# A change to a kernel

A Trainium2 kernel in raw Bass. Each change is traced through the code before it is run; then its result is given, and at the end why.

## The inputs

From the reference program:

~~~python
kernel_name = 'mk_seq_preln_d1_jaxref_r8_9956cf'
_drawn_inputs = setup_inputs
def setup_inputs(seed: int=0):
    np.random.seed(seed)
    _w = jnp.asarray
    def _L0_attn_setup():
        import jax, jax.numpy as jnp
        import numpy as np
        NUM_HEADS = 16
        EPS = 1e-06
        def _split_heads(t, h):
            b, s, d = t.shape
            return t.reshape(b, s, h, d // h).transpose(0, 2, 1, 3)
        key = jax.random.key(seed)
        ks = jax.random.split(key, 6)
        b, s, d = (4, 512, 128)
        scale = 1.0 / np.sqrt(d)
        return {'x': jax.random.normal(ks[0], (b, s, d), dtype=jnp.float32), 'wq': jax.random.normal(ks[1], (d, d), dtype=jnp.float32) * scale, 'wk': jax.random.normal(ks[2], (d, d), dtype=jnp.float32) * scale, 'wv': jax.random.normal(ks[3], (d, d), dtype=jnp.float32) * scale, 'wo': jax.random.normal(ks[4], (d, d), dtype=jnp.float32) * scale, 'bo': jnp.zeros((d,), dtype=jnp.float32)}
    _L0_attn_in = _L0_attn_setup()
    def _L0_ffn_setup():
        import jax, jax.numpy as jnp
        import numpy as np
        D_MODEL = 128
        N_EXPERTS = 16
        TOP_K = 2
        EXPERT_DIM = 128
        SHARED_DIM = 256
        B, T = (2, 128)
        key = jax.random.key(seed)
        ks = jax.random.split(key, 7)
        std = 0.02
        return {'x': jax.random.normal(ks[0], (B, T, D_MODEL), dtype=jnp.float32), 'router_w': jax.random.normal(ks[1], (N_EXPERTS, D_MODEL), dtype=jnp.float32) * std, 'gate_up_w': jax.random.normal(ks[2], (N_EXPERTS, D_MODEL, 2 * EXPERT_DIM), dtype=jnp.float32) * std, 'down_w': jax.random.normal(ks[3], (N_EXPERTS, EXPERT_DIM, D_MODEL), dtype=jnp.float32) * std, 'shared_gate_w': jax.random.normal(ks[4], (SHARED_DIM, D_MODEL), dtype=jnp.float32) * std, 'shared_up_w': jax.random.normal(ks[5], (SHARED_DIM, D_MODEL), dtype=jnp.float32) * std, 'shared_down_w': jax.random.normal(ks[6], (D_MODEL, SHARED_DIM), dtype=jnp.float32) * std}
    _L0_ffn_in = _L0_ffn_setup()
    _d = {'L0_attn_x': _L0_attn_in['x'], 'L0_attn_wq': _L0_attn_in['wq'], 'L0_attn_wk': _L0_attn_in['wk'], 'L0_attn_wv': _L0_attn_in['wv'], 'L0_attn_wo': _L0_attn_in['wo'], 'L0_attn_bo': _L0_attn_in['bo'], 'L0_ffn_router_w': _L0_ffn_in['router_w'], 'L0_ffn_gate_up_w': _L0_ffn_in['gate_up_w'], 'L0_ffn_down_w': _L0_ffn_in['down_w'], 'L0_ffn_shared_gate_w': _L0_ffn_in['shared_gate_w'], 'L0_ffn_shared_up_w': _L0_ffn_in['shared_up_w'], 'L0_ffn_shared_down_w': _L0_ffn_in['shared_down_w']}
    _x0 = _d['L0_attn_x']
    _d['L0_attn_x'] = jax.random.normal(jax.random.fold_in(jax.random.key(seed), 1), (16, 256, 128), dtype=_x0.dtype)
    del _x0
    return _d
def setup_inputs(seed=0):
    import zlib
    import numpy as np
    out = dict(_drawn_inputs(seed))
    spreads = {'L0_attn_bo': (0.0, 0.1)}
    factors = {'L0_attn_wq': 3.425,
     'L0_ffn_router_w': 8.0,
     'L0_ffn_gate_up_w': 8.0,
     'L0_ffn_down_w': 8.0,
     'L0_ffn_shared_gate_w': 6.899,
     'L0_ffn_shared_up_w': 6.837,
     'L0_ffn_shared_down_w': 6.81}
    for name, (base, spread) in spreads.items():
        noise = np.random.default_rng([zlib.crc32(name.encode()), seed]).standard_normal(out[name].shape)
        drawn = base * np.exp(spread * noise) if base else spread * noise
        out[name] = jnp.asarray(drawn.astype(out[name].dtype))
    for name, factor in factors.items():
        out[name] = (out[name] * factor).astype(out[name].dtype)
    return out
~~~

## The kernel

This version passes the check below. Parts that the changes do not touch are left out, as marked.

~~~python
import concourse.bass as bass
from concourse import mybir
from contextlib import ExitStack
P = 128
D = 128
HEADS = 16
HD = D // HEADS
BATCHES, SEQ = 16, 256
TOKENS = BATCHES * SEQ
EXPERTS, TOP_K = 16, 2
EXP_DIM = 128
SHARED = 256
LN_EPS, ATT_EPS = 1e-5, 1e-6
QUAD = 4
QTOK = QUAD * P
NQ = TOKENS // QTOK
# ... lines 17 to 44 stand in the diff
F_SG = EXPERTS * F_EXP
F_SU = F_SG + SHARED
# ... lines 47 to 53 stand in the diff
    x_v = x.rearrange("(q b p j) c -> q p b (j c)", b=SPQ, p=P, j=2)
    out_v = out.rearrange("(q b p j) c -> q p b (j c)", b=SPQ, p=P, j=2)
    with ExitStack() as ctx:
        def sb(name, shape, dt=F32):
            return ctx.enter_context(nc.sbuf_tensor(name, shape, dt))
        def pb(name, shape):
            return ctx.enter_context(nc.psum_tensor(name, shape, F32))
        def sem(name):
            return ctx.enter_context(nc.semaphore(name))
        routed = nc.dram_tensor("routed", ((EXPERTS + 1) * REGION, ROW), F32, kind="Internal").ap()
        results = nc.dram_tensor("results", (PAIRS, D), F32, kind="Internal").ap()
        res_v = results.rearrange("(q b p j k) c -> q p b (j k c)", b=SPQ, p=P, j=2, k=TOP_K)
        X = sb("X", [P, NQ * QTOK])
        X1 = sb("X1", [P, NQ * QTOK])
        ZT = sb("ZT", [P, NQ * QTOK])
        WA = sb("WA", [P, W_ALL])
        WF = sb("WF", [P, F_ALL])
        CN = sb("CN", [P, C_ALL])
        TOK = sb("TOK", [P, NQ * QUAD * TOP_K], U32)
# ... lines 73 to 75 left out
        ones = sb("ones", [P, P], BF16)
        tri = sb("tri", [P, P], BF16)
        eps = sb("eps", [P, 1])
        ident = CN[:, C_IDENT:C_IDENT + P]
# ... lines 80 to 82 left out
        ZB = sb("ZB", [P, NQ * QUAD * TOP_K * ROW])
        Z = ZB[:, :].rearrange("p (q t k r) -> p q t k r", q=NQ, t=QUAD, k=TOP_K)
# ... lines 85 to 88 left out
        rq = sb("rq", [P, QTOK])
        eq = sb("eq", [P, QTOK])
# ... lines 91 to 104 left out
        top_i = sb("top_i", [P, QUAD, 8], U32)
# ... lines 106 to 108 left out
        chosen_all = sb("chosen_all", [P, EXPERTS], BF16)
        slot = sb("slot", [P, QUAD, EXPERTS])
        slot_k = sb("slot_k", [P, QUAD, TOP_K, EXPERTS])
# ... lines 112 to 135 stand in the diff
        pKV = pb("pKV", [P, 2, 256])
        pN = pb("pN", [P, QUAD, 256])
        pZ = pb("pZ", [P, 512])
        pO = pN[:, 0:2, :].rearrange("p a c -> p (a c)")
# ... lines 140 to 146 stand in the diff
        pSU = [pN[:, 0:2, :].rearrange("p a c -> p (a c)"), pN[:, 2:4, :].rearrange("p a c -> p (a c)")]
        pSD = pAT[:, 0:2 * D]
# ... lines 149 to 155 stand in the diff
        c_ln, c_y, c_n1, c_n2 = sem("c_ln"), sem("c_y"), sem("c_n1"), sem("c_n2")
        a_T, a_xT, a_q, a_kv = sem("a_T"), sem("a_xT"), sem("a_q"), sem("a_kv")
        a_rk, a_ek, a_rq, a_eq, a_v = sem("a_rk"), sem("a_ek"), sem("a_rq"), sem("a_eq"), sem("a_v")
        a_kf, a_qf = sem("a_kf"), sem("a_qf")
        b_kv, b_mask, b_num = sem("b_kv"), sem("b_mask"), sem("b_num")
        b_den, b_rden, b_att = sem("b_den"), sem("b_rden"), sem("b_att")
        b_T, b_aT, b_wo = sem("b_T"), sem("b_aT"), sem("b_wo")
        c_x1, c_stats, c_aggr, c_rstd = sem("c_x1"), sem("c_stats"), sem("c_aggr"), sem("c_rstd")
        c_z, c_zdup, c_T, c_zT = sem("c_z"), sem("c_zdup"), sem("c_T"), sem("c_zT")
        c_lg, c_top, c_idx = sem("c_lg"), sem("c_top"), sem("c_idx")
        c_oh, c_ch, c_rank, c_chq, c_cha = sem("c_oh"), sem("c_ch"), sem("c_rank"), sem("c_chq"), sem("c_cha")
# ... lines 167 to 179 stand in the diff
        def wait(eng, semaphore, count):
            if not isinstance(count, int) or count > 0:
                eng.wait_ge(semaphore, count)
        def quad(t, q):
            return t[:, bass.ds(q * QTOK, QTOK)]
# ... lines 185 to 187 left out
            return q if q < 2 else q // 2 + 1
        def wait_apart(eng, semaphore, count):
            eng.wait_ge(semaphore, count)
# ... lines 191 to 204 stand in the diff
            for q in range(NQ):
                sp.dma_start(quad(X, q).rearrange("p (b f) -> p b f", b=SPQ), x_v[q]).then_inc(s_x[q], 16)
# ... lines 207 to 234 stand in the diff
        def _(pool):
            for q in range(NQ):
                pool.wait_ge(c_rows, q + 1)
                pool.wait_ge(c_pay, q + 1)
                wait_apart(pool, c_zdup, q + 1)
                for t in range(QUAD):
                    for k in range(TOP_K):
# ... lines 242 to 257 stand in the diff
            act.dma_start(WA[:, :], w_att).then_inc(s_wa, 16)
            act.dma_start(TOK[:, :], tokid).then_inc(s_tok, 16)
            def rstd(mv, rs, aggr, ln, y, q, tiles=range(QUAD)):
# ... lines 261 to 264 left out
                nc.scalar.activation(rs[:, 1, t], rs[:, 0, t], ACT.Exp, scale=-0.5).then_inc(y, 1)
            act.preload_act_table_set("natural_log_exp_and_others")
            def norm1(q):
                act.wait_ge(a_shift, unit_of(q) + 1)
                wait(act, a_T, q - 1)
                for t in range(QUAD):
                    i = nc.scalar.activation(XN[:, q % 2, t, :], X[:, bass.ds(q * QTOK + t * D, D)], ACT.Identity,
                                             bias=a_rs[:, 5, bass.ds(q * QUAD + t, 1)],
                                             scale=a_rs[:, 4, bass.ds(q * QUAD + t, 1)])
                i.then_inc(a_norm, 1)
            def tokens_t(q):
                act.wait_ge(a_T, q + 1)
                wait(act, a_q, q - 1)
                nc.scalar.copy(XNT[:, q % 2, :], pT[:, :]).then_inc(a_xT, 1)
            def step(s):
                this, att_, last, coming = has(s, 0), has(s, 1), has(s, 2), has(s, -1)
# ... lines 281 to 284 left out
                if this:
                    act.wait_ge(a_kv, s + 1)
                    nc.scalar.activation(rk[:, :, :], pKVN[:, :, 0:D], ACT.Relu, scale=-1.0).then_inc(a_rk, 1)
                    wait(act, b_kv, s - 1)
                    nc.scalar.copy(V[:, s % 2, :, 0:D], pKVN[:, :, D:2 * D]).then_inc(a_v, 1)
                    act.wait_ge(a_rk, s + 1)
                    wait(act, a_kf, s)
                    nc.scalar.activation(ek[:, :, :], rk[:, :, :], ACT.Exp, scale=-1.0).then_inc(a_ek, 1)
                    act.wait_ge(a_q, s + 1)
                    nc.scalar.activation(rq[:, :], pQ[:, :], ACT.Relu, scale=-1.0).then_inc(a_rq, 1)
                if last:
                    act.wait_ge(c_T, s - 1)
                    nc.scalar.copy(quad(ZT, s - 2), pZ[:, :]).then_inc(c_zT, 1)
                if this:
                    act.wait_ge(a_rq, s + 1)
                    wait(act, a_qf, s)
                    nc.scalar.activation(eq[:, :], rq[:, :], ACT.Exp, scale=-1.0).then_inc(a_eq, 1)
# ... lines 302 to 306 left out
                if att_:
                    q = s - 1
                    act.wait_ge(b_T, q + 1)
                    wait(act, b_wo, q)
                    nc.scalar.copy(attT[:, :], pAT).then_inc(b_aT, 1)
                if last:
                    q = s - 2
# ... lines 314 to 319 stand in the diff
                    tokens_t(s + 1)
            rstd(a_mv, a_rs, a_aggr, a_ln, a_y, 0, unit(0))
            norm1(0)
# ... lines 323 to 360 stand in the diff
                act.wait_ge(c_out, q + 1)
                act.dma_start(out_v[q], quad(X1, q).rearrange("p (b f) -> p b f", b=SPQ)).then_inc(s_out, 16)
            act.wait_ge(s_out, 16 * NQ)
        @block.vector
# ... lines 365 to 376 stand in the diff
                i.then_inc(stats, 1)
            def bn_aggr(stat, mv, stats, aggr, q, tiles=range(QUAD)):
# ... lines 379 to 382 left out
            def newton1(mv, rs, y, n1, q, tiles=range(QUAD)):
                t = slice(tiles.start, tiles.stop)
                dve.wait_ge(y, q + 1)
                nc.vector.scalar_tensor_tensor(rs[:, 2, t], mv[:, t, 1], LN_EPS, rs[:, 1, t], ALU.add, ALU.mult).then_inc(n1, 1)
            def newton2(rs, n1, n2, q, tiles=range(QUAD)):
                t = slice(tiles.start, tiles.stop)
                dve.wait_ge(n1, q + 1)
                nc.vector.scalar_tensor_tensor(rs[:, 3, t], rs[:, 2, t], -0.5, rs[:, 1, t], ALU.mult, ALU.mult).then_inc(n2, 1)
            def newton3(rs, n2, rstd, q, tiles=range(QUAD)):
                t = slice(tiles.start, tiles.stop)
                dve.wait_ge(n2, q + 1)
                nc.vector.scalar_tensor_tensor(rs[:, 4, t], rs[:, 3, t], 1.5, rs[:, 1, t], ALU.add, ALU.mult).then_inc(rstd, 1)
            def shift1(u):
                t = slice(unit(u).start, unit(u).stop)
                dve.wait_ge(a_rstd, u + 1)
                nc.vector.scalar_tensor_tensor(a_rs[:, 5, t], a_mv[:, t, 0], -1.0, a_rs[:, 4, t], ALU.mult, ALU.mult).then_inc(a_shift, 1)
            def residual(q):
                dve.wait_ge(b_wo, q + 1)
                nc.vector.tensor_tensor(quad(X1, q), pO, quad(X, q), ALU.add).then_inc(c_x1, 1)
# ... lines 402 to 407 left out
            def mask(q):
                dve.wait_ge(b_kv, q + 1)
                wait(dve, b_num, q)
# ... lines 411 to 413 left out
                nc.vector.tensor_tensor(
                    KV[:, :, D:RK], pKV[:, :, D:D + 1].to_broadcast([P, SPQ, HEADS]),
                    CN[:, C_MASK + D:C_MASK + RK].unsqueeze(1).to_broadcast([P, SPQ, HEADS]),
                    ALU.mult).then_inc(b_mask, 1)
            def attend1(q):
                dve.wait_ge(b_num, q + 1)
                nc.vector.tensor_scalar(den[:, :, :], pN[:, :, D:RK], ATT_EPS, None, ALU.add).then_inc(b_den, 1)
                dve.wait_ge(b_den, q + 1)
                nc.vector.reciprocal(rden[:, :, :], den[:, :, :]).then_inc(b_rden, 1)
            def attend2(q):
                dve.wait_ge(b_rden, q + 1)
                wait(dve, b_T, q)
                nc.vector.tensor_tensor(
                    att[:, :, :].rearrange("p t (h d) -> p t h d", d=HD),
                    pN[:, :, 0:D].rearrange("p t (h d) -> p t h d", d=HD),
                    rden[:, :, :].unsqueeze(3).to_broadcast([P, QUAD, HEADS, HD]), ALU.mult).then_inc(b_att, 1)
# ... lines 430 to 490 left out
            def step(s):
                this, att_, last, tail = has(s, 0), has(s, 1), has(s, 2), has(s, 3)
# ... lines 493 to 525 left out
                if last:
                    route(s - 2)
            def bias_parts():
                dve.wait_ge(s_bo, 16)
                with nc.allow_low_precision("three bfloat16 parts that add up to the float32 number"):
                    nc.vector.tensor_copy(bo_part[0][:, :], bo_row[:, :]).then_inc(s_parts, 1)
                    dve.wait_ge(s_parts, 1)
                    nc.vector.tensor_tensor(bo_rest[:, 0, :], bo_row[:, :], bo_part[0][:, :], ALU.subtract).then_inc(s_parts, 1)
                    dve.wait_ge(s_parts, 2)
                    nc.vector.tensor_copy(bo_part[1][:, :], bo_rest[:, 0, :]).then_inc(s_parts, 1)
                    dve.wait_ge(s_parts, 3)
                    nc.vector.tensor_tensor(bo_rest[:, 1, :], bo_rest[:, 0, :], bo_part[1][:, :], ALU.subtract).then_inc(s_parts, 1)
                    dve.wait_ge(s_parts, 4)
                    nc.vector.tensor_copy(bo_part[2][:, :], bo_rest[:, 1, :]).then_inc(s_parts, 1)
            statistics(0)
            dve.wait_ge(s_cn, 16)
            nc.vector.tensor_copy(tri[:, :], CN[:, C_TRI:C_TRI + P]).then_inc(s_tri, 1)
            newton(0)
            bias_parts()
# ... lines 545 to 564 stand in the diff
                nc.vector.tensor_tensor(sh_h[:, :], pSU[pair], sh_s[:, :], ALU.mult).then_inc(h_h, 1)
            def shared_add(i):
                dve.wait_ge(h_d, i + 1)
# ... lines 568 to 608 stand in the diff
                        shared_h(it + (AHEAD - 1))
                    if j == 9:
# ... lines 611 to 624 stand in the diff
                x1 = quad(X1, q).rearrange("p (t c) -> p t c", t=QUAD)
                nc.vector.tensor_tensor(x1, x1, y_of[:, q, :, 0, :], ALU.add).then_inc(c_sum, 1)
                dve.wait_ge(c_sum, q + 1)
                nc.vector.tensor_tensor(x1, x1, y_of[:, q, :, 1, :], ALU.add).then_inc(c_out, 1)
            def due(k):
                return min(NQ, max(0, 2 * k - 5))
# ... lines 631 to 638 left out
            for q in range(due(HALVES - 1 - AFTER), NQ):
                total(q)
        @block.tensor
        def _(pe):
# ... lines 643 to 646 left out
            pe.wait_ge(s_ones, 1)
# ... lines 648 to 650 left out
            def shared_gu_part(i, part, pair=0):
                f, w0, bank = part // 2, (F_SG, F_SU)[part % 2], (pSG, pSU)[part % 2][pair]
                if part == 0:
                    wait(pe, h_h, i - 1 if isinstance(i, int) else i)
# ... lines 655 to 658 left out
            def shared_d_part(i, t):
                if t == 0:
                    pe.wait_ge(h_h, i + 1)
                    wait(pe, h_add, i)
# ... lines 663 to 674 left out
            def tokens_t(q):
                pe.wait_ge(a_norm, q + 1)
                wait(pe, a_xT, q)
# ... lines 678 to 715 left out
            def logits(q):
                pe.wait_ge(c_zT, q + 1)
                for t in range(QUAD):
                    at = q * QTOK + t * P
# ... lines 720 to 736 left out
            def ranks(q):
                pe.wait_ge(s_tri, 1)
                pe.wait_ge(c_ch, q + 1)
                wait(pe, c_cha, q)
# ... lines 741 to 747 left out
            def step(s):
                this, att_, last, coming = has(s, 0), has(s, 1), has(s, 2), has(s, -1)
                filling, draining = s < 2, s >= NQ
# ... lines 751 to 765 left out
                if s == NQ + 1:
                    pe.wait_ge(c_x1, NQ)
# ... lines 768 to 776 left out
                if att_:
                    if filling:
                        hold(pZ, 3)
                    att_t(s - 1)
                if last:
                    if draining:
                        hold(pT, 3)
# ... lines 784 to 786 left out
                if last:
                    if draining:
                        hold(pT, 6)
                    ranks(s - 2)
            step(-1)
            for s in range(NQ + 2):
                step(s)
# ... lines 794 to 815 stand in the diff
                        shared_gu_part(it + (AHEAD - 1), j - 1)
                    if 7 <= j <= 8:
# ... lines 818 to 842 stand in the diff
                    shared_gu(i + 2)
            pe.wait_ge(t_table, 2)
# ... lines 845 to 859 stand in the diff
            for i in range(AFTER, HALVES):
                shared_d(i)
                if i + 2 < HALVES:
                    shared_gu(i + 2)
def kernel(L0_attn_x, L0_attn_wq, L0_attn_wk, L0_attn_wv, L0_attn_wo, L0_attn_bo, L0_ffn_router_w,
           L0_ffn_gate_up_w, L0_ffn_down_w, L0_ffn_shared_gate_w, L0_ffn_shared_up_w, L0_ffn_shared_down_w):
    import numpy as np
    import concourse.bacc as bacc
    from concourse.bass_utils import run_bass_kernel_spmd
    f32 = np.float32
    t = lambda a: np.asarray(a).T
    w_att = np.ascontiguousarray(np.concatenate(
        [t(L0_attn_wq), t(L0_attn_wk), t(L0_attn_wv), t(L0_attn_wo), t(L0_ffn_router_w)], axis=1))
    experts = np.concatenate([np.asarray(L0_ffn_gate_up_w), np.asarray(L0_ffn_down_w)], axis=2)
    experts = experts.transpose(1, 0, 2).reshape(P, -1)
    s_down = t(L0_ffn_shared_down_w).reshape(SHARED // P, P, D).transpose(1, 0, 2).reshape(P, -1)
    w_ffn = np.ascontiguousarray(np.concatenate(
        [experts, t(L0_ffn_shared_gate_w), t(L0_ffn_shared_up_w), s_down], axis=1))
    i, c = np.arange(P)[:, None], np.arange(P)[None, :]
    e = np.arange(EXPERTS)[None, :]
    consts = np.zeros((P, C_ALL), f32)
    consts[:, C_IDENT:C_IDENT + P] = i == c
    consts[:, C_TRI:C_TRI + P] = i < c
# ... lines 883 to 892 stand in the diff
        "x": np.ascontiguousarray(np.asarray(L0_attn_x).reshape(TOKENS, D)),
        "w_att": w_att,
        "bo": np.ascontiguousarray(np.asarray(L0_attn_bo).reshape(1, D)),
        "w_ffn": w_ffn,
        "consts": consts,
        "tokid": tokid.astype(np.uint32),
# ... lines 899 to 904 left out
    return r.results[0]["out"].reshape(BATCHES, SEQ, D)
~~~

## The check

Each version is built for the chip and then run in the instruction-level simulator with its race detector on. The run must end, and the outputs must be finite and agree with the reference within bounds. A version can fail by a data race, a semaphore race, a deadlock, NaN or inf, wrong values, a read of memory that it has not written, or a refusal by the build. The simulator fills memory that was never written with NaN and refuses most reads of bytes that still belong to an earlier tile. The race detector takes semaphore waits and drains, with what follows from them, as order. Queue order serves between TensorE's matmuls and transposes, except in the row-tile case below; on another engine it does not order a compute instruction's write after an earlier compute instruction's read, whatever the distance. It also counts as data races, when nothing orders them, two engines on one PSUM bank and 32-partition quadrant, reads included; two matmuls from different row tiles of one tiling mode into one bank and quadrant; and two Pool instructions in which different Q7 cores both read or both write the same 16 partitions, the cores being counted from each operand's start partition. A wait on an engine's compute instruction covers its earlier compute instructions. Most reads of SBUF or PSUM bytes last written under another tensor's name are refused, padding included.

## Change 1, to the kernel above

~~~diff
--- before.py
+++ after.py
@@ -17,28 +17,31 @@
 SPQ = QTOK // SEQ
 RK = D + HEADS
 REGION = TOKENS + P
-REGION_BLOCKS = REGION // P
 ROW = D + 2
-SKIP = 1 << 20
 PAIRS = TOP_K * TOKENS
-MAX_BLOCKS = PAIRS // P + EXPERTS - 1
+BLOCKS = PAIRS // P
+MAX_ITEMS = BLOCKS + EXPERTS - 1
 BODY = 16
-TURNS = -(-MAX_BLOCKS // BODY)
-BLOCKS = TURNS * BODY
+TURNS = -(-MAX_ITEMS // BODY)
+ITEMS = TURNS * BODY
 HALF = 2 * P
 HALVES = TOKENS // HALF
-AHEAD = 7
+AHEAD = 5
 AFTER = AHEAD + TURNS - 1
-ACT_PADS = 6
-LEAD = 4
+LEAD = 5
 PARTS = 3
-PAD_PARTS = 16
+PAD_ROWS = 8
+YROW = D + 2
+T_ROW, T_EXP, T_Y = 0, 1, 2
 C_IDENT, C_TRI, C_MASK = 0, P, 2 * P
 C_IOTA = C_MASK + RK
 C_BASE = C_IOTA + EXPERTS
 C_SLOT = C_BASE + EXPERTS
 C_CUM = C_SLOT + 1
-C_ALL = C_CUM + 2 * EXPERTS
+C_STRICT = C_CUM + EXPERTS
+C_ONE = C_STRICT + EXPERTS
+C_BLOCK = C_ONE + EXPERTS
+C_ALL = C_BLOCK + BLOCKS
 W_Q, W_KV, W_O, W_R = 0, D, 3 * D, 4 * D
 W_ALL = 4 * D + EXPERTS
 F_EXP = 2 * EXP_DIM + D
@@ -47,7 +50,7 @@
 F_SD = F_SU + SHARED
 F_ALL = F_SD + SHARED // P * D
 def preln_block(nc, x, w_att, bo, w_ffn, consts, tokid, out):
-    assert BODY % 2 == 0 and AHEAD % 2 == 1 and P == D == EXP_DIM
+    assert BODY % 2 == 0 and AHEAD % 2 == 1 and P == D == EXP_DIM and BLOCKS % PAD_ROWS == 0
     F32, BF16 = mybir.dt.float32, mybir.dt.bfloat16
     U32, I32 = mybir.dt.uint32, mybir.dt.int32
     ALU, ACT, AX = mybir.AluOpType, mybir.ActivationFunctionType, mybir.AxisListType
@@ -112,24 +115,28 @@
         ROWS = sb("ROWS", [P, NQ, QUAD, TOP_K], U32)
         gate_e = sb("gate_e", [P, QUAD, TOP_K])
         gate_1 = sb("gate_1", [P, QUAD, TOP_K])
-        pad = sb("pad", [PAD_PARTS, P // PAD_PARTS, ROW])
+        pad = sb("pad", [P, PAD_ROWS, ROW])
         pad_at = sb("pad_at", [1, EXPERTS], I32)
-        nb_a = sb("nb_a", [EXPERTS, P], I32)
-        nb_b = sb("nb_b", [EXPERTS, P], I32)
-        nb = sb("nb", [EXPERTS, P])
+        cnt_e = sb("cnt_e", [EXPERTS, P])
+        ends_a = sb("ends_a", [EXPERTS, 2, P], I32)
+        ends_b = sb("ends_b", [EXPERTS, 2, P], I32)
+        top_b = sb("top_b", [EXPERTS, P])
+        split = sb("split", [EXPERTS, P])
         before = sb("before", [P, EXPERTS])
-        before_nb = sb("before_nb", [P, EXPERTS])
-        blk = sb("blk", [P, 3])
-        table_f = sb("table_f", [P, 2])
-        table_b = sb("table_b", [1, LEAD + P], I32)
-        table_e = sb("table_e", [1, LEAD + P], I32)
+        before_v = sb("before_v", [P, 2, EXPERTS])
+        item = sb("item", [P, 3])
+        item_b = sb("item_b", [P, 1])
+        item_r = sb("item_r", [P, 2])
+        within = sb("within", [P, BLOCKS], BF16)
+        table_f = sb("table_f", [P, 3])
+        table = sb("table", [1, 3, LEAD + P], I32)
+        done = sb("done", [1, BLOCKS], I32)
         XS = sb("XS", [P, BODY, ROW])
-        Y = sb("Y", [P, BODY, D])
+        Y = sb("Y", [P, (BLOCKS + 1) * YROW])
         xhT = sb("xhT", [P, 2, 2, P])
         sg = sb("sg", [P, 2, EXP_DIM])
         h = sb("h", [P, 2, EXP_DIM])
-        sh_s = sb("sh_s", [P, 2 * HALF])
-        sh_h = sb("sh_h", [P, 2 * HALF])
+        sh_s, sh_h = rq, eq
         pT = pb("pT", [P, 512])
         pQ = pb("pQ", [P, 512])
         pKVN = pb("pKVN", [P, QUAD, 256])
@@ -140,7 +147,7 @@
         pAT = pKV[:, :, :].rearrange("p a c -> p (a c)")
         pL = pZ[:, 0:QUAD * EXPERTS].rearrange("p (t e) -> p t e", e=EXPERTS)
         pR = pZ[:, 128:128 + QUAD * EXPERTS].rearrange("p (t e) -> p t e", e=EXPERTS)
-        pXH = pT[:, 0:2 * P].rearrange("p (a c) -> p a c", a=2)
+        pXH = [pT[:, 0:2 * P].rearrange("p (a c) -> p a c", a=2), pN[:, 2, :].rearrange("p (a c) -> p a c", a=2)]
         pGU = [pQ, pZ]
         pY = pKVN[:, 0, 0:D]
         pSG = [pKVN[:, 2:4, :].rearrange("p a c -> p (a c)"), pQ]
@@ -149,7 +156,7 @@
         s_cn, s_tok, s_wa, s_wf = sem("s_cn"), sem("s_tok"), sem("s_wa"), sem("s_wf")
         waited = sem("waited")
         s_x = [sem(f"s_x{q}") for q in range(NQ)]
-        s_ones, s_pad, s_tri, s_bo, s_parts = sem("s_ones"), sem("s_pad"), sem("s_tri"), sem("s_bo"), sem("s_parts")
+        s_ones, s_tri, s_bo, s_parts = sem("s_ones"), sem("s_tri"), sem("s_bo"), sem("s_parts")
         a_stats, a_aggr, a_rstd, a_norm = sem("a_stats"), sem("a_aggr"), sem("a_rstd"), sem("a_norm")
         a_ln, a_y, a_n1, a_n2 = sem("a_ln"), sem("a_y"), sem("a_n1"), sem("a_n2")
         a_shift = sem("a_shift")
@@ -167,13 +174,14 @@
         c_slot, c_slotk, c_rows = sem("c_slot"), sem("c_slotk"), sem("c_rows")
         c_ge, c_g1, c_pay = sem("c_ge"), sem("c_g1"), sem("c_pay")
         scat = [sem("scat0"), sem("scat1")]
-        t_cnt, t_nba, t_nbb, t_nb, t_cum = sem("t_cnt"), sem("t_nba"), sem("t_nbb"), sem("t_nb"), sem("t_cum")
-        t_v, t_tab, t_row, t_table, t_pad, t_pads = (sem("t_v"), sem("t_tab"), sem("t_row"),
-                                                     sem("t_table"), sem("t_pad"), sem("t_pads"))
+        t_cnt, t_cnts, t_end, t_int, t_shift, t_split = (sem("t_cnt"), sem("t_cnts"), sem("t_end"), sem("t_int"),
+                                                         sem("t_shift"), sem("t_split"))
+        t_cum, t_v, t_tab, t_row, t_table = sem("t_cum"), sem("t_v"), sem("t_tab"), sem("t_row"), sem("t_table")
+        t_pad, t_still, t_pads, t_zero = sem("t_pad"), sem("t_still"), sem("t_pads"), sem("t_zero")
         xs = [sem(f"xs{j}") for j in range(BODY)]
-        ysc = [sem(f"ysc{j}") for j in range(BODY // 2)]
+        ysc = [sem(f"ysc{j}") for j in range(4)]
         s_T, s_xhT, s_gu, s_silu, s_h = sem("s_T"), sem("s_xhT"), sem("s_gu"), sem("s_silu"), sem("s_h")
-        s_D, s_y = sem("s_D"), sem("s_y")
+        s_D, s_acc = sem("s_D"), sem("s_acc")
         h_gu, h_silu, h_h, h_d, h_add = sem("h_gu"), sem("h_silu"), sem("h_h"), sem("h_d"), sem("h_add")
         yl = [sem(f"yl{q}") for q in range(NQ)]
         c_sum, c_out, s_out = sem("c_sum"), sem("c_out"), sem("s_out")
@@ -191,14 +199,10 @@
             eng.sem_inc(waited, 1)
         def has(s, lag):
             return 0 <= s - lag < NQ
-        def values(eng, row, start, count, most):
+        def values(eng, row, most):
             return nc.values_load_multi_w_load_instructions(
-                row[0:1, bass.ds(start, count)], engines=(eng.engine,), min_val=0, max_val=most,
+                row, engines=(eng.engine,), min_val=0, max_val=most,
                 skip_runtime_bounds_check_because="the table is clamped where it is made")[1]
-        def pads(eng, first, count):
-            for at in values(eng, pad_at, first, count, EXPERTS * REGION - P):
-                eng.dma_start(routed[bass.ds(at, P), :].rearrange("(p r) c -> p r c", p=PAD_PARTS),
-                              pad[:, :, :]).then_inc(t_pads, 16)
         block = ctx.enter_context(nc.Block())
         @block.sync
         def _(sp):
@@ -207,28 +211,35 @@
                 if q == 0:
                     sp.dma_start(bo_row[:, :], bo).then_inc(s_bo, 16)
             sp.dma_start(WF[:, :], w_ffn).then_inc(s_wf, 16)
-            sp.wait_ge(s_pad, 1)
-            sp.dma_start(routed[EXPERTS * REGION:EXPERTS * REGION + P, :].rearrange("(p r) c -> p r c", p=PAD_PARTS),
-                         pad[:, :, :]).then_inc(t_pads, 16)
+            sp.wait_ge(t_pad, 1)
+            for g in range(EXPERTS + 1):
+                sp.dma_start(routed[g * REGION:g * REGION + P, :].rearrange("(p r) c -> p r c", r=PAD_ROWS),
+                             pad[0:P // PAD_ROWS, :, :]).then_inc(t_still, 16)
+            sp.dma_start(Y[:, 0:BLOCKS * YROW].rearrange("p (a f) -> p a f", f=PAD_ROWS * ROW),
+                         pad[:, :, :].rearrange("p r c -> p (r c)").unsqueeze(1)
+                         .to_broadcast([P, BLOCKS // PAD_ROWS, PAD_ROWS * ROW])).then_inc(t_zero, 16)
+            sp.dma_start(Y[:, BLOCKS * YROW:], pad[:, 0, :]).then_inc(t_zero, 16)
+            sp.wait_ge(t_still, 16 * (EXPERTS + 1))
             sp.wait_ge(t_pad, 2)
-            pads(sp, 0, EXPERTS - ACT_PADS)
-            def places(it):
-                return values(sp, table_b, it * BODY + LEAD, BODY, EXPERTS * REGION_BLOCKS)
-            def load(it, at):
+            for at in values(sp, pad_at[0:1, :], EXPERTS * REGION):
+                sp.dma_start(routed[bass.ds(at, P), :], pad[:, 0, :]).then_inc(t_pads, 16)
+            def rows(it):
+                return values(sp, table[0:1, T_ROW, bass.ds(it * BODY + LEAD, BODY)], EXPERTS * REGION)
+            def load(it, at, first):
                 for j in range(BODY):
-                    if j % 2 == 0:
-                        wait(sp, ysc[j // 2], it * 32)
-                    sp.dma_start(XS[:, j, :], routed[bass.ds(at[j] * P, P), :]).then_inc(xs[j], 16)
+                    if j % 2 == 0 and not first:
+                        sp.wait_ge(s_acc, it * BODY + (j + 2 - BODY))
+                    sp.dma_start(XS[:, j, :], routed[bass.ds(at[j], P), :]).then_inc(xs[j], 16)
             sp.wait_ge(t_table, 2)
-            at = places(0)
-            sp.wait_ge(t_pads, 16 * (EXPERTS + 1))
+            at = rows(0)
+            sp.wait_ge(t_pads, 16 * EXPERTS)
             for s_ in scat:
                 sp.wait_ge(s_, 16 * QUAD * TOP_K * NQ // 2)
-            load(0, at)
+            load(0, at, True)
             with sp.Fori(1, TURNS) as it:
-                load(it, places(it))
+                load(it, rows(it), False)
             for s_ in ysc:
-                sp.wait_ge(s_, 32 * TURNS)
+                sp.wait_ge(s_, 16 * BLOCKS // 4)
             for q in range(NQ):
                 sp.dma_start(YL[:, q, :].rearrange("p (b f) -> p b f", b=SPQ), res_v[q]).then_inc(yl[q], 16)
         @block.gpsimd
@@ -242,16 +253,16 @@
                         nc.gpsimd.indirect_dma_start(
                             routed, bass.IndirectOffsetOnAxis(ap=ROWS[:, q, t, k:k + 1], axis=0),
                             Z[:, q, t, k, :], None).then_inc(scat[q % 2], 16)
-            def scatter(it, apart):
-                for j in range(BODY):
-                    if j % apart == 0:
-                        wait_apart(pool, s_y, it * BODY + (j + apart))
-                    nc.gpsimd.indirect_dma_start(
-                        results, bass.IndirectOffsetOnAxis(ap=XS[:, j, D:D + 1].bitcast(U32), axis=0),
-                        Y[:, j, :], None, bounds_check=PAIRS - 1, oob_is_err=False).then_inc(ysc[j // 2], 16)
-            scatter(0, 1)
-            with pool.Fori(1, TURNS) as it:
-                scatter(it, 2)
+            last = [b for b in range(BLOCKS) if b < 4 or (b < 16 and b % 2 == 1) or b % 4 == 3]
+            pool.wait_ge(t_table, 2)
+            need = [pool.value_load(done[0:1, b:b + 1], min_val=1, max_val=ITEMS) for b in last]
+            for b in range(BLOCKS):
+                if b == 0 or b - 1 in last:
+                    at = next(i for i in range(len(last)) if last[i] >= b)
+                    wait_apart(pool, s_acc, need[at])
+                nc.gpsimd.indirect_dma_start(
+                    results, bass.IndirectOffsetOnAxis(ap=Y[:, b * YROW + D:b * YROW + D + 1].bitcast(U32), axis=0),
+                    Y[:, b * YROW:b * YROW + D], None).then_inc(ysc[b % 4], 16)
         @block.scalar
         def _(act):
             act.dma_start(CN[:, :], consts).then_inc(s_cn, 16)
@@ -314,6 +325,8 @@
                     act.wait_ge(c_top, q + 1)
                     wait(act, c_g1, q)
                     nc.scalar.activation(gate_e[:, :, :], top[:, :, 0:TOP_K], ACT.Exp, scale=-1.0).then_inc(c_ge, 1)
+                    if q == NQ - 1:
+                        act.preload_act_table_set("silu_and_others")
                     act.wait_ge(c_z, q + 1)
                     nc.scalar.copy(Z[:, q, :, 1, 0:D], Z[:, q, :, 0, 0:D]).then_inc(c_zdup, 1)
                 if coming:
@@ -323,38 +336,38 @@
             rstd(a_mv, a_rs, a_aggr, a_ln, a_y, 1, unit(1))
             for s in range(-1, NQ + 2):
                 step(s)
+            def item_t(n, j, rows=True, hid=True):
+                a, b = (0 if rows else 1), (2 if hid else 1)
+                act.wait_ge(s_T, n + 1)
+                wait(act, s_D, n - 4)
+                if rows:
+                    wait(act, s_gu, n - 1)
+                nc.scalar.copy(xhT[:, j % 2, a:b, :], pXH[j % 2][:, a:b, :]).then_inc(s_xhT, 1)
             def silu(n, j):
                 act.wait_ge(s_gu, n + 1)
                 wait(act, s_h, n - 1)
                 nc.scalar.activation(sg[:, j % 2, :], pGU[j % 2][:, 0:EXP_DIM], ACT.Silu).then_inc(s_silu, 1)
-            def scaled(n, j):
-                act.wait_ge(s_D, n + 1)
-                nc.scalar.activation(Y[:, j, :], pY, ACT.Copy, scale=XS[:, j, D + 1:D + 2]).then_inc(s_y, 1)
             def shared(i, pair=0):
                 act.wait_ge(h_gu, i + 1)
                 wait(act, h_h, i)
                 nc.scalar.activation(sh_s[:, :], pSG[pair][:, :], ACT.Silu).then_inc(h_silu, 1)
-            shared(0)
-            act.wait_ge(t_pad, 2)
-            for i in range(1, AHEAD):
-                if i <= ACT_PADS // 2:
-                    pads(act, EXPERTS - ACT_PADS + 2 * (i - 1), 2)
+            for i in range(AHEAD):
                 shared(i, i % 2)
             def body(it, first):
                 for j in range(BODY):
                     n = it * BODY + j
                     if not first and j == 5:
                         shared(it + (AHEAD - 1))
+                    item_t(n, j, hid=not (first and j < 3))
                     if not (first and j < 1):
                         silu(n - 1, (j - 1) % BODY)
-                    if not (first and j < 4):
-                        scaled(n - 4, (j - 4) % BODY)
             body(0, True)
             with act.Fori(1, TURNS) as it:
                 body(it, False)
-            silu(BLOCKS - 1, BODY - 1)
-            for k in range(4, 0, -1):
-                scaled(BLOCKS - k, BODY - k)
+            for k in range(3):
+                item_t(ITEMS + k, k, rows=False)
+                if k == 0:
+                    silu(ITEMS - 1, BODY - 1)
             for i in range(AFTER, HALVES):
                 shared(i, i % 2)
             for q in range(NQ):
@@ -365,12 +378,10 @@
         def _(dve):
             nc.vector.memset(ones[:, :], 1.0)
             nc.vector.memset(chosen_all[:, :], 0.0)
-            nc.vector.memset(table_e[0:1, 0:LEAD], 0).then_inc(t_table, 1)
+            nc.vector.memset(table[0:1, :, 0:LEAD], 0).then_inc(t_table, 1)
             nc.vector.memset(eps[:, :], LN_EPS)
             nc.vector.memset(pad[:, :, :], 0.0).then_inc(t_pad, 1)
             nc.vector.memset(V[:, :, :, D:D + 1], 1.0).then_inc(s_ones, 1)
-            dve.wait_ge(t_pad, 1)
-            nc.vector.memset(pad[:, :, D:D + 1].bitcast(U32), SKIP).then_inc(s_pad, 1)
             def bn_stats(src, at, stat, stats, tiles=range(QUAD)):
                 for t in tiles:
                     i = nc.vector.bn_stats(stat[:, t, :], src[:, bass.ds(at + t * D, D)])
@@ -545,20 +556,24 @@
             statistics(1)
             newton(1)
             dve.wait_ge(s_tok, 16)
-            nc.vector.tensor_copy(Z[:, :, :, :, D].bitcast(U32),
+            nc.vector.tensor_copy(Z[:, :, :, :, D],
                                   TOK[:, :].rearrange("p (q t k) -> p q t k", q=NQ, t=QUAD))
             statistics(2)
             for s in range(NQ + 3):
                 step(s)
-            def transposed(n, j, rows=True, hid=True):
-                a, b = (0 if rows else 1), (2 if hid else 1)
-                dve.wait_ge(s_T, n + 1)
-                wait(dve, s_D, n - 4)
-                nc.vector.tensor_copy(xhT[:, j % 2, a:b, :], pXH[:, a:b, :]).then_inc(s_xhT, 1)
             def hidden(n, j):
                 dve.wait_ge(s_silu, n + 1)
+                wait(dve, s_T, n + 2)
                 nc.vector.tensor_tensor(h[:, j % 2, :], pGU[j % 2][:, EXP_DIM:2 * EXP_DIM], sg[:, j % 2, :],
                                         ALU.mult).then_inc(s_h, 1)
+            def gather(n, j, y):
+                wait(dve, s_acc, n)
+                index = Y[:, D:].bitcast(U32)[:, bass.ds(y, 1)]
+                nc.vector.tensor_tensor(index, XS[:, j, D:D + 1], index, ALU.add)
+                dve.wait_ge(s_D, n + 1)
+                part = Y[:, bass.ds(y, D)]
+                nc.vector.scalar_tensor_tensor(part, pY, XS[:, j, D + 1:D + 2], part,
+                                               ALU.mult, ALU.add).then_inc(s_acc, 1)
             def shared_h(i, pair=0):
                 dve.wait_ge(h_silu, i + 1)
                 wait(dve, h_d, i)
@@ -568,41 +583,51 @@
                 x1 = X1[:, bass.ds(i * HALF, HALF)]
                 nc.vector.tensor_tensor(x1, pSD, x1, ALU.add).then_inc(h_add, 1)
             dve.wait_ge(t_cnt, 1)
-            cnt = pZ[0:EXPERTS, 0:P]
-            nc.vector.tensor_scalar(nb_a[:, :], cnt, float(P - 1), None, ALU.add).then_inc(t_nba, 1)
             nc.vector.tensor_tensor(pad_at[0:1, :], pZ[0:1, 256:256 + EXPERTS], CN[0:1, C_BASE:C_BASE + EXPERTS],
                                     ALU.add).then_inc(t_pad, 1)
-            dve.wait_ge(t_nba, 1)
-            nc.vector.tensor_single_scalar(nb_b[:, :], nb_a[:, :], 7, ALU.arith_shift_right).then_inc(t_nbb, 1)
-            dve.wait_ge(t_nbb, 1)
-            nc.vector.tensor_copy(nb[:, :], nb_b[:, :]).then_inc(t_nb, 1)
+            nc.vector.tensor_copy(cnt_e[:, :], pZ[0:EXPERTS, 0:P]).then_inc(t_cnts, 1)
+            dve.wait_ge(t_end, 1)
+            end = pZ[0:EXPERTS, P:2 * P]
+            nc.vector.tensor_scalar(ends_a[:, 0, :], end, float(P - 1), None, ALU.add)
+            nc.vector.tensor_copy(ends_a[:, 1, :], end).then_inc(t_int, 1)
+            dve.wait_ge(t_int, 1)
+            nc.vector.tensor_single_scalar(ends_b[:, :, :], ends_a[:, :, :], 7, ALU.arith_shift_right).then_inc(t_shift, 1)
+            dve.wait_ge(t_shift, 1)
+            nc.vector.tensor_copy(top_b[:, :], ends_b[:, 0, :])
+            nc.vector.tensor_tensor(split[:, :], ends_b[:, 0, :], ends_b[:, 1, :], ALU.subtract).then_inc(t_split, 1)
             shared_h(0)
             dve.wait_ge(t_cum, 1)
-            cum = pZ[:, 0:EXPERTS]
-            nbs = pZ[:, EXPERTS:2 * EXPERTS]
             slot_id = CN[:, C_SLOT:C_SLOT + 1]
-            nc.vector.tensor_scalar(before[:, :], cum, slot_id, None, ALU.is_le).then_inc(t_v, 1)
+            nc.vector.tensor_scalar(before[:, :], pZ[:, 0:EXPERTS], slot_id, None, ALU.is_le).then_inc(t_v, 1)
             dve.wait_ge(t_v, 1)
-            nc.vector.tensor_tensor(before_nb[:, :], before[:, :], nbs, ALU.mult).then_inc(t_v, 1)
-            nc.vector.tensor_reduce(blk[:, 0:1], before[:, :], AX.X, ALU.add).then_inc(t_v, 1)
+            nc.vector.tensor_tensor(before_v[:, :, :], before[:, :].unsqueeze(1).to_broadcast([P, 2, EXPERTS]),
+                                    pZ[:, EXPERTS:3 * EXPERTS].rearrange("p (a e) -> p a e", a=2), ALU.mult).then_inc(t_v, 1)
+            nc.vector.tensor_reduce(item[:, 0:1], before[:, :], AX.X, ALU.add).then_inc(t_v, 1)
             dve.wait_ge(t_v, 3)
-            nc.vector.tensor_reduce(blk[:, 1:2], before_nb[:, :], AX.X, ALU.add).then_inc(t_v, 1)
-            nc.vector.tensor_scalar(blk[:, 2:3], blk[:, 0:1], float(REGION_BLOCKS), slot_id, ALU.mult, ALU.add).then_inc(t_v, 1)
-            nc.vector.tensor_scalar(table_f[:, 1:2], blk[:, 0:1], float(EXPERTS - 1), float(F_EXP), ALU.min, ALU.mult)
-            dve.wait_ge(t_v, 5)
-            nc.vector.tensor_scalar(table_f[:, 0:1], blk[:, 2:3], blk[:, 1:2], float(EXPERTS * REGION_BLOCKS),
-                                    ALU.subtract, ALU.min).then_inc(t_tab, 1)
+            nc.vector.tensor_reduce(item[:, 1:3], before_v[:, :, :], AX.X, ALU.add).then_inc(t_v, 1)
+            nc.vector.tensor_scalar(table_f[:, T_EXP:T_EXP + 1], item[:, 0:1], float(EXPERTS - 1), float(F_EXP), ALU.min, ALU.mult)
+            dve.wait_ge(t_v, 4)
+            nc.vector.tensor_scalar(item_b[:, :], item[:, 1:2], -1.0, slot_id, ALU.mult, ALU.add).then_inc(t_v, 1)
+            nc.vector.tensor_scalar(item_r[:, 0:1], item[:, 0:1], float(REGION), item[:, 2:3], ALU.mult, ALU.subtract).then_inc(t_v, 1)
+            dve.wait_ge(t_v, 6)
+            nc.vector.scalar_tensor_tensor(item_r[:, 1:2], item_b[:, :], float(P), item_r[:, 0:1], ALU.mult, ALU.add).then_inc(t_v, 1)
+            nc.vector.tensor_scalar(table_f[:, T_Y:T_Y + 1], item_b[:, :], float(BLOCKS), float(YROW), ALU.min, ALU.mult)
+            nc.vector.tensor_scalar(within[:, :], CN[:, C_BLOCK:C_BLOCK + BLOCKS], item_b[:, :], None, ALU.is_ge)
+            dve.wait_ge(t_v, 7)
+            nc.vector.tensor_scalar(table_f[:, T_ROW:T_ROW + 1], item_r[:, 1:2], float(P), float(EXPERTS * REGION),
+                                    ALU.add, ALU.min).then_inc(t_tab, 1)
             shared_h(1, 1)
             shared_add(0)
             dve.wait_ge(t_row, 1)
-            nc.vector.tensor_copy(table_b[0:1, LEAD:], pZ[0:1, P:2 * P])
-            nc.vector.tensor_copy(table_e[0:1, LEAD:], pZ[0:1, 2 * P:3 * P]).then_inc(t_table, 1)
+            nc.vector.tensor_copy(done[0:1, :], pZ[0:1, 64:64 + BLOCKS])
+            nc.vector.tensor_copy(table[0:1, :, LEAD:], pZ[0:1, P:4 * P].rearrange("p (a c) -> p a c", a=3)).then_inc(t_table, 1)
             for i in range(1, AHEAD):
                 if i + 1 < AHEAD:
                     shared_h(i + 1, (i + 1) % 2)
-                if i + 1 < AHEAD:
                     shared_add(i)
+            dve.wait_ge(t_zero, 32)
             def body(it, first):
+                y = values(dve, table[0:1, T_Y, bass.ds(it * BODY, BODY)], BLOCKS * YROW)
                 for j in range(BODY):
                     n = it * BODY + j
                     if not first and j == 6:
@@ -611,14 +636,16 @@
                         shared_add(it + (AHEAD - 1))
                     if not (first and j < 2):
                         hidden(n - 2, (j - 2) % BODY)
-                    transposed(n, j, hid=not (first and j < 3))
+                    if not (first and j < LEAD):
+                        gather(n - LEAD, (j - LEAD) % BODY, y[j])
             body(0, True)
             with dve.Fori(1, TURNS) as it:
                 body(it, False)
-            for k in range(3):
+            y = values(dve, table[0:1, T_Y, ITEMS:ITEMS + LEAD], BLOCKS * YROW)
+            for k in range(LEAD):
                 if k < 2:
-                    hidden(BLOCKS - 2 + k, BODY - 2 + k)
-                transposed(BLOCKS + k, k, rows=False)
+                    hidden(ITEMS - 2 + k, BODY - 2 + k)
+                gather(ITEMS - LEAD + k, BODY - LEAD + k, y[k])
             def total(q):
                 dve.wait_ge(yl[q], 16)
                 dve.wait_ge(h_add, 2 * q + 2)
@@ -794,22 +821,27 @@
             def transposes(n, it, j, rows=True, hid=True):
                 if rows:
                     pe.wait_ge(xs[j], it * 16 + 16)
-                wait(pe, s_xhT, n)
+                wait(pe, s_xhT, n - 1)
                 if rows:
-                    i = nc.tensor.transpose(pXH[:, 0, :], XS[:, j, 0:D], ident)
+                    i = nc.tensor.transpose(pXH[j % 2][:, 0, :], XS[:, j, 0:D], ident)
                 if hid:
                     pe.wait_ge(s_h, n - 2)
-                    i = nc.tensor.transpose(pXH[:, 1, :], h[:, (j - 3) % 2, :], ident)
+                    i = nc.tensor.transpose(pXH[j % 2][:, 1, :], h[:, (j - 3) % 2, :], ident)
                 i.then_inc(s_T, 1)
             def gate_up(n, j, w):
+                pe.wait_ge(s_xhT, n + 1)
+                wait(pe, s_h, n - 1)
                 nc.tensor.matmul(pGU[j % 2][:, 0:2 * EXP_DIM], xhT[:, j % 2, 0, :],
                                  WF[:, bass.ds(w, 2 * EXP_DIM)], start=True, stop=True).then_inc(s_gu, 1)
             def down(n, j, w):
-                wait(pe, s_y, n)
+                pe.wait_ge(s_xhT, n + 4)
+                wait(pe, s_acc, n)
                 nc.tensor.matmul(pY, xhT[:, (j + 3) % 2, 1, :], WF[:, 2 * EXP_DIM:][:, bass.ds(w, D)],
                                  start=True, stop=True).then_inc(s_D, 1)
+            def experts(it, start, count):
+                return values(pe, table[0:1, T_EXP, bass.ds(it * BODY + start, count)], (EXPERTS - 1) * F_EXP)
             def body(it, first):
-                w = values(pe, table_e, it * BODY, BODY + LEAD, (EXPERTS - 1) * F_EXP)
+                w = experts(it, 1, BODY + 3)
                 for j in range(BODY):
                     n = it * BODY + j
                     if not first and 1 <= j <= 4:
@@ -818,25 +850,31 @@
                         shared_d_part(it + (AHEAD - 1), j - 7)
                     transposes(n, it, j, hid=not (first and j < 3))
                     if not (first and j < 1):
-                        gate_up(n - 1, (j - 1) % BODY, w[j - 1 + LEAD])
+                        gate_up(n - 1, (j - 1) % BODY, w[j + 3])
                     if not (first and j < 4):
-                        down(n - 4, (j - 4) % BODY, w[j - 4 + LEAD])
+                        down(n - 4, (j - 4) % BODY, w[j])
             pe.wait_ge(c_cha, NQ)
             pe.wait_ge(c_slot, NQ)
             nc.tensor.matmul(pZ[0:EXPERTS, 0:P], chosen_all[:, :], ones[:, :], start=True, stop=True)
             nc.tensor.matmul(pZ[0:1, 256:256 + EXPERTS], ones[:, 0:1], chosen_all[:, :], start=True, stop=True).then_inc(t_cnt, 1)
+            pe.wait_ge(t_cnts, 1)
+            nc.tensor.matmul(pZ[0:EXPERTS, P:2 * P], CN[0:EXPERTS, C_CUM:C_CUM + EXPERTS], cnt_e[:, :],
+                             start=True, stop=True).then_inc(t_end, 1)
             pe.wait_ge(c_zT, NQ)
             shared_gu(1)
-            pe.wait_ge(t_nb, 1)
+            pe.wait_ge(t_split, 1)
             pe.wait_ge(t_pad, 2)
-            nc.tensor.matmul(pZ[:, 0:2 * EXPERTS], nb[:, :], CN[0:EXPERTS, C_CUM:C_CUM + 2 * EXPERTS],
+            nc.tensor.matmul(pZ[:, 0:2 * EXPERTS], split[:, :], CN[0:EXPERTS, C_STRICT:C_STRICT + 2 * EXPERTS],
+                             start=True, stop=False)
+            nc.tensor.matmul(pZ[:, 0:EXPERTS], top_b[:, :], CN[0:EXPERTS, C_ONE:C_ONE + EXPERTS], start=False, stop=True)
+            nc.tensor.matmul(pZ[:, 2 * EXPERTS:3 * EXPERTS], cnt_e[:, :], CN[0:EXPERTS, C_ONE:C_ONE + EXPERTS],
                              start=True, stop=True).then_inc(t_cum, 1)
             shared_d(0)
             shared_gu(2)
             pe.wait_ge(t_tab, 1)
-            for a in range(2):
-                i = nc.tensor.matmul(pZ[0:1, 128 + a * P:128 + (a + 1) * P], table_f[:, a:a + 1], ident, start=True, stop=True)
-            i.then_inc(t_row, 1)
+            for a in (T_ROW, T_EXP, T_Y):
+                nc.tensor.matmul(pZ[0:1, (a + 1) * P:(a + 2) * P], table_f[:, a:a + 1], ident, start=True, stop=True)
+            nc.tensor.matmul(pZ[0:1, 64:64 + BLOCKS], ones[:, 0:1], within[:, :], start=True, stop=True).then_inc(t_row, 1)
             for i in range(1, AHEAD - 1):
                 shared_d(i)
                 if i + 2 < AHEAD:
@@ -845,15 +883,13 @@
             body(0, True)
             with pe.Fori(1, TURNS) as it:
                 body(it, False)
-            w = values(pe, table_e, BLOCKS, LEAD, (EXPERTS - 1) * F_EXP)
+            w = experts(TURNS, 1, 4)
             for k in range(4):
                 if k < 3:
-                    transposes(BLOCKS + k, 0, k, rows=False)
-                else:
-                    pe.wait_ge(s_xhT, BLOCKS + k)
+                    transposes(ITEMS + k, 0, k, rows=False)
                 if k == 0:
-                    gate_up(BLOCKS - 1, BODY - 1, w[LEAD - 1])
-                down(BLOCKS - 4 + k, BODY - 4 + k, w[LEAD - 4 + k])
+                    gate_up(ITEMS - 1, BODY - 1, w[3])
+                down(ITEMS - 4 + k, BODY - 4 + k, w[k])
             pe.wait_ge(h_h, AFTER)
             shared_gu(AFTER)
             shared_gu(AFTER + 1)
@@ -883,10 +919,12 @@
     consts[:, C_MASK:C_MASK + D] = i // HD == c // HD
     consts[:, C_MASK + D:C_MASK + RK] = i // HD == e
     consts[:, C_IOTA:C_IOTA + EXPERTS] = e
-    consts[:, C_BASE:C_BASE + EXPERTS] = e * REGION
+    consts[:, C_BASE:C_BASE + EXPERTS] = P + e * REGION
     consts[:, C_SLOT:C_SLOT + 1] = i
     consts[0:EXPERTS, C_CUM:C_CUM + EXPERTS] = i[:EXPERTS] <= e
-    consts[0:EXPERTS, C_CUM + EXPERTS:C_ALL] = i[:EXPERTS] == e
+    consts[0:EXPERTS, C_STRICT:C_STRICT + EXPERTS] = i[:EXPERTS] < e
+    consts[0:EXPERTS, C_ONE:C_ONE + EXPERTS] = i[:EXPERTS] == e
+    consts[:, C_BLOCK:C_BLOCK + BLOCKS] = np.arange(BLOCKS)[None, :]
     q, b, j, k = np.meshgrid(np.arange(NQ), np.arange(SPQ), np.arange(2), np.arange(TOP_K), indexing="ij")
     tokid = ((q * QTOK + b * SEQ + j) * TOP_K + k).reshape(1, -1) + 2 * TOP_K * i
     arrays = {
~~~

### Trace

1. Hunks in order.
- Constants: `REGION_BLOCKS` and `SKIP` go. BLOCKS=64, MAX_ITEMS=79, TURNS=5, ITEMS=80, AHEAD=5, AFTER=9, LEAD=5. New columns in `CN`.
- Buffers: `ends_a/b`, `split`, `item*`, `within`, `table`, `done`. Y becomes 65·130 floats, and `sh_s, sh_h = rq, eq`.
- PSUM: `pXH[1]` is `pN[:, 2, :]`.
- Semaphores: t_*, four ysc, `s_acc` for `s_y`.
- sync: zero rows, Y zeroing, trailing pads, loads by row.
- gpsimd: 64 static scatters gated by `done`.
- scalar: `item_t` replaces `scaled`; table preload.
- vector: float token id, table arithmetic, `gather`.
- tensor: new table matmuls and new waits.
- host: constants.

2. Table arithmetic. `end` is the inclusive count sum. `top_b`=ceil(end/128), `split`=ceil−floor. Columns 0:16 of pZ get the strict sum of split plus `top_b`, which telescopes to items through expert e. Columns 16:32 are split and 32:48 are counts. For counts 200, 100: tops 2, 3, splits 1, 1, cumulative items 2, 4. Slot 2 gives e=1 and block 2−1=1. Its row is 1·REGION−200+128+128, so region row 56: 72 head-pad rows, then 56 data rows. Data begins at row 200 of the sorted order, partition 72 of block 1. This agrees. Unused slots give block ≥64, clamped to 64, and row clamped to 16·REGION, which is zeroed.

3. PSUM accumulation for it: the first matmul starts columns 0:32, the second (`start=False`) adds on 0:16, and only then does a `start=True` touch 32:48. The Trainium skill (PSUM) says that clears bits, not data; the group is finished, so the values stand.

4. pZ between engines. The `end` matmul waits `t_cnts`, after both DVE reads. The next writes wait `t_split`, after the `end` reads. The row matmuls wait `t_tab`, after the last of the reads. Columns 64:128, 128:512 are read before t_table=2, which the tensor queue awaits before pZ serves as `pGU[1]`. No bank overlap remains.

5. `t_v` values: 1, then 2 and 3, reduce 4, `item_b` 5, `item_r0` 6, `item_r1` 7. Waits 1, 3, 4, 6, 7 each precede their consumers. `within` reads `item_b` behind wait 6 and is covered by `t_tab`.

6. Does the vector queue load `table` with no wait on its own copy? `shared_h(2)` follows the copy; the tensor queue's `shared_d(2)` waits h_h≥3; `shared_add(2)` waits h_d≥3. A wait on a compute instruction covers earlier compute instructions of the engine, so the copy is complete by that chain.

7. Regions. Head pads write rows g·REGION..+128 and finish (`t_still` 272) before the trailing pads at P+e·REGION+count. At count 4096 a trailing pad falls on the next head, both zero and ordered. Scattered rows lie between. `t_pads` waits 256 for 16 DMAs. The highest row used is 16·REGION+127, inside 17·REGION.

8. Zeroing Y: 8320 floats as 8 × 1040 from `pad`, plus 130 more; `t_zero` 32 is awaited before the first gather. Index bounds: `Y[:, D:]` has 8322 columns, and y=8320 plus 1 fits; `ds(8320,128)` ends at 8448 of 8450.

9. `gather`: the index add reads XS before `wait s_D`. Is the load ordered? At the same step `hidden(n+3)` waits s_T≥n+5, and the transpose of item n waited on `xs[j]`. In the tail `hidden(79)` covers all of them. The start wait s_acc≥n orders the read-modify-write against the former gather, index included. Ids are at most 8191, exact in fp32 (Trainium skill, VectorE: exact below 2^24). One PSUM input, pY; XS and Y start at partition 0. Pad rows give id 0, gate 0, zero product. Each block row receives one real row.

10. Table offsets. y[j]=table[16it+j], item 16it+j−5. w[i] is item 16it+i−4, so gate_up takes i=j+3 and down i=j; the count 19 reaches 18. Tails: y from 80 is items 75..79; w[0..3] is items 76..79.

11. XS reuse: turn 1, j=0 waits s_acc≥2, items 0 and 1 gathered; j=14 waits 16. Gather 15 occurs at step 20, which needs only XS slots 0..4 of turn 1, so no cycle.

12. Pipeline at step m: transposes(m) needs copy m−2 and hidden(m−3); gate_up(m−1) needs copy m−1 and hidden(m−3); down(m−4) needs copy m−1 and gather(m−5). ACT copies m (s_T≥m+1, s_D≥m−4, s_gu≥m−1), then silu(m−1). DVE does hidden(m−2) with s_T≥m, then gather(m−5) with s_D≥m−4. For m=20: gather(15) needs down(15), issued at tensor step 19, whose needs are copy 18 and gather 14. Everything points backward. xhT: x slot freed by gate_up(m−2), h slot by down(m−5), h by the transpose at n+1.

13. Tail: copies 80, 81, 82 need s_D≥76, 77, 78; downs 75, 76, 77 come before the respective transposes' successors. down(79) needs s_xhT≥83 and s_acc≥79. gather(79) needs s_D≥80. All are met.

14. `pXH[1]` shares a bank with `pSU[1]`. Last use before the body is half 3; `shared_d(3)` waits h_h≥4, behind its reads. Body halves use pair 0, the other pN bank. After the body `shared_gu(9)` takes pair 1; down(79) waited all copies, and transposes(81) waited s_h≥79, so pQ is free too. Half 4 is put through d and add in body(0) at j 7–9. Half counts then run 5..8 and 9..15.

15. `rq` as `sh_s`: ACT's write in `shared(0)` follows h_gu, whose matmul uses pSU[0] in pN. The printed `pe.wait_ge(c_x1, NQ)` depends on attention of quad 7, thus on reads of rq and eq. The line issuing `shared_gu(0)` is left out, but pN is needed by the residual first. Sizes are both 512.

16. Scatters: `done[b]` counts items with block ≤b; `last` ends at 63, and each group waits the last member's value. Block 64 is never scattered. Each ysc gets 16·16=256, as awaited. Results are read only afterwards. 22 registers on gpsimd compare with 20 on the tensor queue before.

17. Space: Y grows 25.6 KB and 4 KB goes; the total cannot be formed, since lines with YL are left out.

18. The riskiest new access is the early XS read in `gather`, closed by the s_T wait in `hidden`. Remaining doubt lies in space and the float/uint32 add. The forecast is a pass.

Verdict before the run: it passes the check (chance of passing: 77 in 100).

### Result

The version passed the check.

## Why change 1 passed

A near version failed with a data race:

~~~text
PsumBankConflict: PSUM bank conflict (core 0): PE WRITE(pZ) and the earlier DVE READ(pZ) both use PSUM bank 7, partitions 0-31, and nothing orders them: the earlier instruction is DVE instruction #419 and engine PE is only synchronized with DVE instructions through #418.
Prior Instruction I-2361 : DVE TensorTensor out=[dt.int32@pad_at_set:[[16, 1], [1, 16]]] in=[dt.float32@pZ_set+256:[[512, 1], [1, 16]], dt.float32@CN_set+416:[[545, 1], [1, 16]]] op=AluOpType.add  update:S[t_pad]++1
[cut]
~~~

From that version to this one (the hunks that bear on the fault; 8 others are left out):

~~~diff
--- before.py
+++ after.py
@@ -583,7 +584,7 @@
                 nc.vector.tensor_tensor(x1, pSD, x1, ALU.add).then_inc(h_add, 1)
             dve.wait_ge(t_cnt, 1)
-            nc.vector.tensor_copy(cnt_e[:, :], pZ[0:EXPERTS, 0:P]).then_inc(t_cnts, 1)
             nc.vector.tensor_tensor(pad_at[0:1, :], pZ[0:1, 256:256 + EXPERTS], CN[0:1, C_BASE:C_BASE + EXPERTS],
                                     ALU.add).then_inc(t_pad, 1)
+            nc.vector.tensor_copy(cnt_e[:, :], pZ[0:EXPERTS, 0:P]).then_inc(t_cnts, 1)
             dve.wait_ge(t_end, 1)
             end = pZ[0:EXPERTS, P:2 * P]
~~~

The easiest break is in the count arithmetic. The matmul that writes `pZ[0:EXPERTS, P:2 * P]` enters a bank that the Vector engine has just read twice. One read forms `pad_at` from `pZ[0:1, 256:256 + EXPERTS]`. The other copies `pZ[0:EXPERTS, 0:P]` into `cnt_e`. The columns differ, but both reads and the write touch one bank in partitions 0-31. The matmul waits only for `pe.wait_ge(t_cnts, 1)`.

In the passing version the `cnt_e` copy, which increments `t_cnts`, comes second. By the checker's rule that a wait on an engine's compute instruction covers its earlier compute instructions, that wait covers the `pad_at` read as well.

The near version issued the copy first and the `pad_at` add after it. Its message names the add, instruction #419, with the tensor engine synchronised only through #418. #418 is likely the `cnt_e` copy. The message prints no operands for the write; the `end` matmul is likely the one, since `pe.wait_ge(t_pad, 2)` stands only before the later `split` matmul. The deciding bank rule is in the message and the check's text. The Trainium skill's PSUM page supports it: disjoint columns of one bank and quadrant still collide.

The trace in hindsight. The forecast was right. Step 4 decided it: "The `end` matmul waits `t_cnts`, after both DVE reads" is the order that the near version lacked. Step 9 has one false detail: "In the tail `hidden(79)` covers all of them". `gather(75)` is issued at k=0, before `hidden(79)`; `hidden(78)` covers it with s_T≥80, that is 78+2. The conclusion stands. Step 18 called the early XS read the riskiest access, while the near run broke in the pZ reads. Step 15 leaned on an omitted `shared_gu(0)` line, step 14 on the unprinted choice of pair in `shared_gu`, and step 17 could form no total. The pass settles the space doubt and the float/uint32 add in the simulator; the chip was not run.

To carry over. When a matmul is added to a PSUM bank and quadrant that another engine has just read several times, check that the increment it waits for sits on the last of those reads in that engine's order, or on a later compute instruction of that engine, even where the columns are disjoint.
